# A change to a kernel

A Trainium2 kernel in raw Bass. Each change is traced through the code before it is run; then its result is given, and at the end why.

## The inputs

From the reference program:

~~~python
kernel_name = 'mk_adaln_d1_jaxref_r8_2581e8'
~~~

The reference program's inputs, by name, type and shape:

~~~text
L0_attn_x: float32 [16, 512, 128]
L0_attn_Wq: float32 [128, 128]
L0_attn_bq: float32 [128]
L0_attn_Wk: float32 [128, 128]
L0_attn_bk: float32 [128]
L0_attn_Wv: float32 [128, 128]
L0_attn_bv: float32 [128]
L0_attn_Wo: float32 [128, 128]
L0_attn_bo: float32 [128]
L0_attn_ln_g: float32 [128]
L0_attn_ln_b: float32 [128]
L0_ffn_router_w: float32 [128, 8]
L0_ffn_w_in: float32 [8, 128, 128]
L0_ffn_b_in: float32 [8, 128]
L0_ffn_w_out: float32 [8, 128, 128]
L0_ffn_b_out: float32 [8, 128]
L0_c: float32 [16, 128]
L0_wmod: float32 [128, 768]
~~~

## The kernel

This version passes the check below. Parts that the changes do not touch are left out, as marked.

~~~python
from contextlib import ExitStack
import concourse.bass as bass
from concourse import mybir
F32 = mybir.dt.float32
F32R = mybir.dt.float32r
ALU = mybir.AluOpType
ACT = mybir.ActivationFunctionType
AX = mybir.AxisListType
P = 128
LN_EPS = 1e-5
GATE_MIN = 0.25
HEAD_DIM = 8
DMA = 16
def adaln_block(nc, x, Wq, bq, Wk, bk, Wv, bv, Wo, bo, ln_g, ln_b, router_w, w_in, b_in, w_out, b_out, c, wmod, out, gate_scratch, route_scratch):
    NB, NTOK, C = x.shape
    T = NTOK // P
    NE = router_w.shape[1]
    HEADS = C // HEAD_DIM
    NMOD = wmod.shape[1] // C
    ROW = 32
    U = 4
    ON_POOL = (1, 3)
    PARTS = 4
# ... lines 24 to 26 left out
    with ExitStack() as ctx:
        def sb(name, shape, dt=F32):
            return ctx.enter_context(nc.sbuf_tensor(name, shape, dt))
        def sem(name):
            return ctx.enter_context(nc.semaphore(name))
        ident = sb("ident", [P, P])
        ones_col = sb("ones_col", [P, 1])
        neg_half = sb("neg_half", [P, T])
        blockmask = sb("blockmask", [P, P])
        w_nat = sb("w_nat", [P, 4, P])
        wqv_hi = sb("wqv_hi", [P, 2, P], F32R)
        wqv_lo = sb("wqv_lo", [P, 2, P], F32R)
        wk_hi = sb("wk_hi", [P, P], F32R)
        wk_lo = sb("wk_lo", [P, P], F32R)
        woT = sb("woT", [P, P])
        wo_gain = sb("wo_gain", [P, P])
        NROW = NE + 3
        rows = sb("rows", [NROW, P])
        cols = sb("cols", [P, NROW])
        bo_bc = sb("bo_bc", [NB, P])
        bv_mask = sb("bv_mask", [P, P])
        bq_ld = sb("bq_ld", [33, P])
        bq_tmp = sb("bq_tmp", [33, P], F32R)
        bq_pad = sb("bq_pad", [P, P], F32R)
        bq_ones = sb("bq_ones", [P, P], F32R)
        bq_ones32 = sb("bq_ones32", [P, P])
        rw = sb("rw", [P, NE])
        win = sb("win", [P, NE, P])
        win_hi = sb("win_hi", [P, NE, P], F32R)
        win_lo = sb("win_lo", [P, NE, P], F32R)
        wout = sb("wout", [P, NE, P])
        bout_ld = sb("bout_ld", [2 * NE, P])
        bout_hi = sb("bout_hi", [P, P], F32R)
        bout_lo = sb("bout_lo", [P, P], F32R)
        c_sb = sb("c_sb", [NB, P])
        silu_c = sb("silu_c", [NB, P])
        silu_cT = sb("silu_cT", [P, NB])
        wmod_sb = sb("wmod_sb", [P, NMOD, P])
        modT = sb("modT", [P, NB, 5])
        gsign_b = sb("gsign_b", [P, NB])
        gabs_b = sb("gabs_b", [P, NB])
        gsign_a = sb("gsign_a", [NB, P])
        gabs_a = sb("gabs_a", [NB, P])
        ga_rows = sb("ga_rows", [NB, 2, P])
        lnb_bc = sb("lnb_bc", [P, NB])
        attn_const = sb("attn_const", [NB, P])
# ... lines 73 to 120 left out
        top2 = sb("top2", [P, T, 8])
# ... lines 122 to 129 left out
        gate2 = sb("gate2", [P, T, P])
# ... lines 131 to 136 left out
        pH = ctx.enter_context(nc.psum_tensor("pH", [P, 2, NTOK], F32))
        pC = ctx.enter_context(nc.psum_tensor("pC", [P, NTOK], F32))
        pY = ctx.enter_context(nc.psum_tensor("pY", [P, NTOK], F32))
        pB = ctx.enter_context(nc.psum_tensor("pB", [P, NTOK], F32))
        pQV = ctx.enter_context(nc.psum_tensor("pQV", [P, T, 2, P], F32))
        pA = ctx.enter_context(nc.psum_tensor("pA", [P, NTOK], F32))
        pQV_flat = pQV[:, :, :, :].rearrange("p t w c -> p (t w c)")
        pQT = pQV_flat[:, 0:NTOK]
        pS = pC[:, 0:P]
        pSSQ = pB[:, T * NE:T * NE + T]
        q_view = pQV[:, :, 0, :].rearrange("p t (h d) -> p t h d", d=HEAD_DIM)
        s = {n: sem(n) for n in (
            "x_loaded loads_a loads_b const_set const_ready silu_ready tr_w tr_small cols_ready w_hi_ready prep_w mm_mod prep_mod "
            "mm_const rows_ready gates_stored gates_loaded prep_v prep_b prep_c  "
            "st1_done mv1_done ve1_done rstd1_ready xn1_ready "
            "hT_done modA_ready h_ready hhi_ready hlo_ready kT_done kmax_done kbmax_done kshift_ready ek_exp kinv_ready qv_done qmax_done qs_ready v_ready "
            "eq_ready qsum_done qinv_ready qn_ready ekT_done ek_ready qT_done qT_ready state_done s1_done s2_done smean_done s_ready out_done "
# ... lines 154 to 157 left out
        ).split() + [f"part{j}_{half}" for j in range(PARTS) for half in range(2)]}
        def w(eng, name, value):
            if not (isinstance(value, int) and value <= 0):
                eng.wait_ge(s[name], value)
        def weighed(b, e):
            if e < 0:
                b, e = b - 1, e + NE
            mine = [i for i in range(NE) if (i in ON_POOL) == (e in ON_POOL)]
            return "vp_done" if e in ON_POOL else "v_done", len(mine) * b + mine.index(e) + 1
        LOADS_A = 12
        LOADS_B = 7
        N_FULL = NB - 4
        def run(eng, step):
            for b in (-4, -3, -2, -1, 0):
                step(b, b % 2)
            with eng.Fori(1, N_FULL - 2, 2) as i:
                step(i, 1)
                step(i + 1, 0)
            for b in range(N_FULL - 1, NB + 1):
                step(b, b % 2)
        def has(b, stage):
            return not isinstance(b, int) or 0 <= b + stage < NB
        block = ctx.enter_context(nc.Block())
        @block.sync
        def _(sp):
            sp.dma_start(x_all[:, 0, :, :], x_v[0]).then_inc(s["x_loaded"], DMA)
            def spread_mod_gates():
                sp.wait_ge(s["rows_ready"], 3)
                sp.dma_start(gate_scratch, ga_rows[:, :, :].rearrange("b w c -> b (w c)")).then_inc(s["gates_stored"], DMA)
                sp.wait_ge(s["gates_stored"], DMA)
                sp.dma_start(gates[:, :, :, :].rearrange("p b w c -> p (b w c)"),
                             gate_scratch.rearrange("(a b) n -> a (b n)", a=1).to_broadcast([P, NB * 2 * P])).then_inc(s["gates_loaded"], DMA)
            def step(b, par):
                nxt = (par + 1) % 2
                if has(b, 5):
                    sp.wait_ge(s["x_loaded"], DMA * (b + 5))
                    sp.dma_start(x_all[:, b + 5, :, :], x_v[b + 5]).then_inc(s["x_loaded"], DMA)
                if isinstance(b, int) and b == -3:
                    spread_mod_gates()
                if has(b, -1):
                    sp.wait_ge(s["out_ready"], b)
                    sp.dma_start(out_v[b - 1], x_all[:, b - 1, :, :]).then_inc(s["stored"], DMA)
                if has(b, 1):
                    sp.wait_ge(s["gf_ready"], b + 2)
                    sp.dma_start(route_scratch[nxt], gate_rows[ROW:ROW + NE, :]).then_inc(s["row_stored"], DMA)
                    sp.wait_ge(s["row_stored"], DMA * (b + 2))
                    for j in range(PARTS):
                        es = slice(j * NE // PARTS, (j + 1) * NE // PARTS)
                        sp.dma_start(gate_bc[:, nxt, es, :].rearrange("p e n -> p (e n)"),
                                     route_scratch[nxt, es, :].rearrange("(a e) n -> a (e n)", a=1).to_broadcast([P, NE // PARTS * NTOK])
                                     ).then_inc(s[f"part{j}_{nxt}"], DMA)
            run(sp, step)
            sp.wait_ge(s["stored"], DMA * NB)
        @block.gpsimd
        def _(pool):
            pool.memset(ident[:, :], 0.0).then_inc(s["const_set"], 1)
            pool.memset(blockmask[:, :], 1.0).then_inc(s["const_set"], 1)
            pool.memset(neg_half[:, :], -0.5)
            pool.memset(ones_col[:, :], 1.0)
            pool.memset(gate2[:, :, :], 0.0)
            pool.memset(top2[:, :, :], 3.0e38).then_inc(s["const_set"], 1)
            pool.wait_ge(s["const_set"], 1)
            pool.affine_select(out=ident[:, :], in_=ident[:, :], compare_op=ALU.not_equal, fill=1.0, base=0,
                               pattern=[[-1, P]], channel_multiplier=1).then_inc(s["const_ready"], 1)
            pool.wait_ge(s["const_set"], 2)
            bm = blockmask[:, :].rearrange("p (h d) -> p h d", d=HEAD_DIM)
            pool.affine_select(out=bm, in_=bm, compare_op=ALU.is_ge, fill=0.0, base=0,
                               pattern=[[-HEAD_DIM, HEADS], [0, HEAD_DIM]], channel_multiplier=1).then_inc(s["const_set"], 1)
            pool.wait_ge(s["const_set"], 4)
            pool.affine_select(out=bm, in_=bm, compare_op=ALU.is_ge, fill=0.0, base=HEAD_DIM - 1,
                               pattern=[[HEAD_DIM, HEADS], [0, HEAD_DIM]], channel_multiplier=-1).then_inc(s["const_ready"], 1)
            def rstd_L(n):
                pool.wait_ge(s["ve1_done"], n + 1)
                pool.tensor_tensor(rstd1[:, :], ve1[:, :], neg_half[:, :], ALU.pow).then_inc(s["rstd1_ready"], 1)
            def mod_A(n):
                pool.tensor_copy(modA[:, :], modT[:, n, 0:2]).then_inc(s["modA_ready"], 1)
            def mod_B(n, par):
                w(pool, "h2hi_ready", n - 1)
                pool.tensor_copy(modB[:, par, :], modT[:, n, 2:4]).then_inc(s["modB_ready"], 1)
            def mod_G(b, par):
                w(pool, "yg_ready", b - 1)
                pool.tensor_copy(modG[:, par, :], modT[:, b, 4:5]).then_inc(s["modG_ready"], 1)
            def gated_const(n):
                pool.tensor_tensor(x_all[:, n, :, :], x_all[:, n, :, :],
                                   gates[:, n, 1, :].unsqueeze(1).to_broadcast([P, T, P]), ALU.add).then_inc(s["xg_ready"], 1)
                pool.tensor_tensor(wog[:, :], wo_gain[:, :], gates[:, n, 0, :], ALU.mult).then_inc(s["wog_ready"], 1)
            def rstd_O(n):
                pool.wait_ge(s["veo_done"], n + 1)
                pool.tensor_tensor(rstd_o[:, :], ve_o[:, :], neg_half[:, :], ALU.pow).then_inc(s["rstdo_ready"], 1)
            def h2_low(n, par):
                pool.wait_ge(s["h2hi_ready"], n + 1)
                pool.tensor_tensor(h2_lo[:, par, :], h2[:, :], h2_hi[:, par, :].bitcast(F32), ALU.subtract).then_inc(s["h2lo_ready"], 1)
            def weigh(b, par, e):
                pool.wait_ge(s["gelu_done"], NE * b + e + 1)
                pool.wait_ge(s[f"part{e * PARTS // NE}_{par}"], DMA // 2 * (b + 2 - par))
                w(pool, "mm2_done", NE * b + e - U + 1)
                pool.tensor_tensor(v[:, e % U, :], u[:, e % U, :], gate_bc[:, par, e, :], ALU.mult).then_inc(s["vp_done"], 1)
            def rstd_B(n):
                pool.wait_ge(s["ve2_done"], n + 1)
                pool.tensor_tensor(rstd2[:, :], ve2[:, :], neg_half[:, :], ALU.pow).then_inc(s["rstd2_ready"], 1)
            def step(b, par):
                Y, M, B, A2, A1, L = (has(b, k) for k in range(-1, 5))
                nxt = (par + 1) % 2
                if isinstance(b, int) and b == -3:
                    pool.wait_ge(s["prep_mod"], 5)
                if isinstance(b, int) and b == -2:
                    pool.wait_ge(s["gates_loaded"], DMA)
                    pool.wait_ge(s["prep_c"], 1)
                if B:
                    mod_B(b + 1, nxt)
                if M:
                    mod_G(b, par)
                if A1:
                    mod_A(b + 3)
                if L:
                    rstd_L(b + 4)
                if A2:
                    gated_const(b + 2)
                if M:
                    weigh(b, par, 1)
                if B:
                    h2_low(b + 1, nxt)
                if M:
                    weigh(b, par, 3)
                if A2:
                    rstd_O(b + 2)
                    rstd_B(b + 2)
            run(pool, step)
        @block.scalar
        def _(act):
            la, lb = s["loads_a"], s["loads_b"]
            act.dma_start(c_sb[:, :], c).then_inc(la, DMA)
            act.dma_start(wmod_sb[:, :, :], wmod.rearrange("k (j c) -> k j c", j=NMOD)).then_inc(la, DMA)
            for j, wt in enumerate((Wq, Wv, Wk, Wo)):
                act.dma_start(w_nat[:, j, :], wt).then_inc(la, DMA)
            act.dma_start(rows[0:NE, :], b_in).then_inc(la, DMA)
            for j, r in enumerate((bk, ln_g, ln_b)):
                act.dma_start(rows[NE + j:NE + j + 1, :], r.rearrange("(a n) -> a n", a=1)).then_inc(la, DMA)
            act.dma_start(bo_bc[:, :], bo.rearrange("(a n) -> a n", a=1).to_broadcast([NB, P])).then_inc(la, DMA)
            act.dma_start(bv_mask[:, :], bv.rearrange("(a n) -> a n", a=1).to_broadcast([P, P])).then_inc(la, DMA)
            act.dma_start(bq_ld[0:1, :], bq.rearrange("(a n) -> a n", a=1)).then_inc(lb, DMA)
            act.dma_start(bq_ld[32:33, :], bq.rearrange("(a n) -> a n", a=1)).then_inc(lb, DMA)
            act.dma_start(rw[:, :], router_w).then_inc(lb, DMA)
            act.dma_start(win[:, :, :], w_in.rearrange("e d h -> d e h")).then_inc(lb, DMA)
            act.dma_start(wout[:, :, :], w_out.rearrange("e h d -> h e d")).then_inc(lb, DMA)
            act.dma_start(bout_ld[0:NE, :], b_out).then_inc(lb, DMA)
            act.dma_start(bout_ld[NE:2 * NE, :], b_out).then_inc(lb, DMA)
            act.wait_ge(la, DMA * LOADS_A)
            act.activation(silu_c[:, :], c_sb[:, :], ACT.Silu).then_inc(s["silu_ready"], 1)
            act.wait_ge(s["tr_w"], 4)
            act.activation(wqv_hi[:, :, :].rearrange("p a c -> p (a c)"), pQT[:, 0:2 * P], ACT.Copy).then_inc(s["w_hi_ready"], 1)
            act.activation(wk_hi[:, :], pQT[:, 2 * P:3 * P], ACT.Copy).then_inc(s["w_hi_ready"], 1)
            act.activation(woT[:, :], pQT[:, 3 * P:4 * P], ACT.Copy).then_inc(s["w_hi_ready"], 1)
            act.wait_ge(lb, DMA * LOADS_B)
            act.activation(win_hi[:, :, :], win[:, :, :], ACT.Copy).then_inc(s["w_hi_ready"], 1)
            def h_evac(n):
                act.wait_ge(s["hT_done"], n + 1)
                act.wait_ge(s["modA_ready"], n + 1)
                act.activation(h[:, :], pA[:, :], ACT.Identity, bias=modA[:, 1:2], scale=modA[:, 0:1]).then_inc(s["h_ready"], 1)
                act.activation(h_hi[:, :], pA[:, :], ACT.Identity, bias=modA[:, 1:2], scale=modA[:, 0:1]).then_inc(s["hhi_ready"], 1)
            def h2_evac(n, par):
                act.wait_ge(s["h2T_done"], n + 1)
                act.wait_ge(s["modB_ready"], n + 1)
                w(act, "h2lo_ready", n)
                act.activation(h2[:, :], pB[:, :], ACT.Identity, bias=modB[:, par, 1:2], scale=modB[:, par, 0:1]).then_inc(s["h2_ready"], 1)
                act.activation(h2_hi[:, par, :], pB[:, :], ACT.Identity, bias=modB[:, par, 1:2], scale=modB[:, par, 0:1]).then_inc(s["h2hi_ready"], 1)
            def exp_k(n):
                act.wait_ge(s["kshift_ready"], n + 1)
                act.activation(ekT[:, :], pA[:, :], ACT.Exp, bias=kshift[:, 0:1], accum_out=ksum[:, :]).then_inc(s["ek_exp"], 1)
            def exp_q(n):
                act.wait_ge(s["qs_ready"], n + 1)
# ... lines 329 to 332 left out
            def ek_evac(n):
                act.wait_ge(s["ekT_done"], n + 1)
                act.activation(ek[:, :, :].rearrange("p t c -> p (t c)"), pA[:, :], ACT.Copy).then_inc(s["ek_ready"], 1)
            def qT_evac(n):
                act.wait_ge(s["qT_done"], n + 1)
                act.activation(qT[:, :], pQT, ACT.Copy).then_inc(s["qT_ready"], 1)
            def v_evac(n):
                act.wait_ge(s["qs_ready"], n + 1)
                act.activation(v_sb[:, :, :], pQV[:, :, 1, :], ACT.Copy).then_inc(s["v_ready"], 1)
            def outT_evac(n):
                act.wait_ge(s["out_done"], n + 1)
                act.activation(sq[:, :], pC[:, :], ACT.Square).then_inc(s["sq_ready"], 1)
                act.activation(outT[:, :], pC[:, :], ACT.Copy).then_inc(s["outT_ready"], 1)
            def gateT_evac(n, par):
                act.wait_ge(s["gateT_done"], n + 1)
                w(act, "row_stored", DMA * n)
                act.activation(gate_rows[ROW:ROW + NE, :], pB[ROW:ROW + NE, :], ACT.Copy).then_inc(s["gf_ready"], 1)
                act.activation(gateT[:, par, :], pB[:, :], ACT.Copy).then_inc(s["gateT_ready"], 1)
            def gelu(b, e):
                act.wait_ge(s["mm1_done"], NE * b + e + 1)
                w(act, *weighed(b, e - U))
                act.activation(u[:, e % U, :], pH[:, e % 2, :], ACT.Gelu_apprx_tanh, bias=cols[:, e:e + 1]).then_inc(s["gelu_done"], 1)
            def y_gate(b, par):
                act.wait_ge(s["mm2_done"], NE * (b + 1))
                act.wait_ge(s["modG_ready"], b + 1)
                act.activation(yg[:, :], pY[:, :], ACT.Copy, scale=modG[:, par, 0:1]).then_inc(s["yg_ready"], 1)
            def step(b, par):
                Y, M, B, A2, A1, L = (has(b, k) for k in range(-1, 5))
                nxt = (par + 1) % 2
                if M:
                    gelu(b, 0)
                if A1:
                    h_evac(b + 3)
                if B:
                    h2_evac(b + 1, nxt)
                if M:
                    gelu(b, 1)
                if Y:
                    y_gate(b - 1, nxt)
                if M:
                    gelu(b, 2)
                if A2:
                    outT_evac(b + 2)
                if M:
                    gelu(b, 3)
                if B:
                    exp_router(b + 1)
                if A1:
                    exp_k(b + 3)
                    exp_q(b + 3)
                    v_evac(b + 3)
                if M:
                    gelu(b, 4)
                    gelu(b, 5)
                if B:
                    gateT_evac(b + 1, nxt)
                if A1:
                    ek_evac(b + 3)
                if M:
                    gelu(b, 6)
                    gelu(b, 7)
                if A1:
                    qT_evac(b + 3)
            run(act, step)
        @block.tensor
        def _(pe):
            mm = pe.matmul
            pe.wait_ge(s["const_ready"], 1)
            pe.wait_ge(s["loads_a"], DMA * LOADS_A)
            for j in range(4):
                pe.transpose(pQT[:, j * P:(j + 1) * P], w_nat[:, j, :], ident[:, :]).then_inc(s["tr_w"], 1)
            pe.transpose(pA[:, 0:NROW], rows[:, :], ident[0:NROW, 0:NROW]).then_inc(s["tr_small"], 1)
            pe.wait_ge(s["silu_ready"], 1)
            pe.transpose(pH[:, 0, 0:NB], silu_c[:, :], ident[0:NB, 0:NB]).then_inc(s["tr_small"], 1)
            pe.wait_ge(s["cols_ready"], 3)
            for i, j in enumerate((1, 0, 4, 3, 5)):
                mm(pB[:, i * NB:(i + 1) * NB], wmod_sb[:, j, :], silu_cT[:, :], start=True, stop=True)
            mm(pY[0:NB, 0:P], silu_cT[:, :], wmod_sb[:, 2, :], start=True, stop=True)
            pe.wait_ge(s["w_hi_ready"], 3)
            mm(pY[0:NB, P:2 * P], lnb_bc[:, :], woT[:, :], start=True, stop=True).then_inc(s["mm_mod"], 1)
            pe.wait_ge(s["prep_w"], 7)
            def hT(n):
                pe.wait_ge(s["xn1_ready"], T * (n + 1))
                w(pe, "ek_ready", n)
# ... lines 417 to 419 left out
            def kT(n):
                pe.wait_ge(s["hlo_ready"], n + 1)
                mm(pA[:, :], wk_hi[:, :], h_hi[:, :], start=True, stop=False)
                mm(pA[:, :], wk_lo[:, :], h_hi[:, :], start=False, stop=False)
                mm(pA[:, :], wk_hi[:, :], h_lo[:, :], start=False, stop=True).then_inc(s["kT_done"], 1)
            def qv(n):
                w(pe, "qT_ready", n)
# ... lines 427 to 515 left out
            def step(b, par):
                Y, M, B, A2, A1, L = (has(b, k) for k in range(-1, 5))
                nxt = (par + 1) % 2
                if M:
                    hidden(b, par, 0)
                if Y:
                    combine(b - 1, nxt, 6)
                if A1:
                    hT(b + 3)
                if B:
                    h2T(b + 1)
                if M:
                    hidden(b, par, 1)
                if Y:
                    combine(b - 1, nxt, 7)
                if A2:
                    state(b + 2)
                if M:
                    hidden(b, par, 2)
                if B:
                    logits(b + 1)
                if A1:
                    kT(b + 3)
                if M:
                    combine(b, par, 0)
                if A2:
                    attend(b + 2)
                if M:
                    hidden(b, par, 3)
                if A1:
                    qv(b + 3)
                if M:
                    combine(b, par, 1)
                    hidden(b, par, 4)
                if A2:
                    ssq(b + 2)
                    project(b + 2)
                if M:
                    combine(b, par, 2)
                if Y:
                    y_turn(b - 1)
                if M:
                    hidden(b, par, 5)
                    combine(b, par, 3)
                if A1:
                    ek_back(b + 3)
                if B:
                    gate_turn(b + 1)
                if M:
                    hidden(b, par, 6)
                    combine(b, par, 4)
                    hidden(b, par, 7)
                if A1:
                    q_turn(b + 3)
                if M:
                    combine(b, par, 5)
            run(pe, step)
        @block.vector
        def _(dve):
            dve.memset(bq_pad[:, :].bitcast(F32), 0.0)
            dve.memset(bq_ones32[:, :], 0.0)
            dve.memset(bout_hi[:, :].bitcast(F32), 0.0)
            dve.memset(bout_lo[:, :].bitcast(F32), 0.0).then_inc(s["prep_v"], 1)
            dve.wait_ge(s["prep_v"], 1)
            dve.memset(bq_ones32[0:1, :], 1.0)
            dve.memset(bq_ones32[32:33, :], 1.0).then_inc(s["prep_v"], 1)
            dve.wait_ge(s["prep_v"], 2)
            dve.tensor_copy(bq_ones[:, :], bq_ones32[:, :]).then_inc(s["prep_w"], 1)
            dve.wait_ge(s["tr_small"], 1)
            dve.tensor_copy(cols[:, :], pA[:, 0:NROW]).then_inc(s["cols_ready"], 1)
            dve.wait_ge(s["cols_ready"], 1)
            dve.tensor_copy(lnb_bc[:, :], cols[:, NE + 2:NE + 3].to_broadcast([P, NB])).then_inc(s["cols_ready"], 1)
            dve.wait_ge(s["tr_small"], 2)
            dve.tensor_copy(silu_cT[:, :], pH[:, 0, 0:NB]).then_inc(s["cols_ready"], 1)
            dve.wait_ge(s["w_hi_ready"], 3)
            dve.tensor_tensor(wqv_lo[:, :, :].rearrange("p a c -> p (a c)"), pQT[:, 0:2 * P],
                              wqv_hi[:, :, :].rearrange("p a c -> p (a c)").bitcast(F32), ALU.subtract).then_inc(s["prep_w"], 1)
            dve.tensor_tensor(wk_lo[:, :], pQT[:, 2 * P:3 * P], wk_hi[:, :].bitcast(F32), ALU.subtract).then_inc(s["prep_w"], 1)
            dve.tensor_scalar(wo_gain[:, :], woT[:, :], cols[:, NE + 1:NE + 2], None, ALU.mult).then_inc(s["prep_c"], 1)
            dve.wait_ge(s["mm_mod"], 1)
            pmod = pB[:, 0:5 * NB].rearrange("p (i b) -> p i b", b=NB)
            for i, plus in enumerate((1.0, 0.0, 1.0, 0.0)):
                dve.tensor_scalar(modT[:, :, i], pmod[:, i, :], plus, None, ALU.add).then_inc(s["prep_mod"], 1)
            def hold_gate(sign, mag, src, dst, done):
                dve.tensor_scalar(sign, src, 0.0, 2.0, ALU.is_ge, ALU.mult)
                dve.tensor_copy(mag, src).then_inc(s["prep_v"], 1)
                hold_gate.count += 1
                dve.wait_ge(s["prep_v"], hold_gate.count)
                dve.scalar_tensor_tensor(out=mag, in0=mag, scalar=-1.0, in1=src, op0=ALU.mult, op1=ALU.max).then_inc(s["prep_v"], 1)
                hold_gate.count += 1
                dve.wait_ge(s["prep_v"], hold_gate.count)
                dve.tensor_scalar(mag, mag, GATE_MIN, None, ALU.max).then_inc(s["prep_v"], 1)
                hold_gate.count += 1
                dve.wait_ge(s["prep_v"], hold_gate.count)
                dve.scalar_tensor_tensor(out=dst, in0=sign, scalar=-1.0, in1=mag, op0=ALU.add, op1=ALU.mult).then_inc(s[done], 1)
            hold_gate.count = 2
            hold_gate(gsign_b[:, :], gabs_b[:, :], pmod[:, 4, :], modT[:, :, 4], "prep_mod")
            hold_gate(gsign_a[:, :], gabs_a[:, :], pY[0:NB, 0:P], ga_rows[:, 0, :], "rows_ready")
            dve.tensor_tensor(attn_const[:, :], pY[0:NB, P:2 * P], bo_bc[:, :], ALU.add).then_inc(s["rows_ready"], 1)
            dve.wait_ge(s["rows_ready"], 2)
            dve.tensor_tensor(ga_rows[:, 1, :], ga_rows[:, 0, :], attn_const[:, :], ALU.mult).then_inc(s["rows_ready"], 1)
            dve.wait_ge(s["const_ready"], 2)
            dve.wait_ge(s["loads_a"], DMA * LOADS_A)
            dve.tensor_tensor(bv_mask[:, :], bv_mask[:, :], blockmask[:, :], ALU.mult).then_inc(s["prep_b"], 1)
            dve.wait_ge(s["loads_b"], DMA * LOADS_B)
            dve.tensor_copy(bq_pad[0:1, :], bq_ld[0:1, :]).then_inc(s["prep_w"], 1)
            dve.tensor_copy(bq_tmp[32:33, :], bq_ld[32:33, :])
            dve.tensor_copy(bout_hi[0:2 * NE, :], bout_ld[:, :]).then_inc(s["prep_v"], 1)
            dve.wait_ge(s["prep_v"], hold_gate.count + 1)
            dve.tensor_tensor(bq_pad[32:33, :], bq_ld[32:33, :], bq_tmp[32:33, :].bitcast(F32), ALU.subtract).then_inc(s["prep_w"], 1)
            dve.tensor_tensor(bout_lo[0:2 * NE, :], bout_ld[:, :], bout_hi[0:2 * NE, :].bitcast(F32), ALU.subtract).then_inc(s["prep_w"], 1)
            dve.wait_ge(s["w_hi_ready"], 4)
            dve.tensor_tensor(win_lo[:, :, :], win[:, :, :], win_hi[:, :, :].bitcast(F32), ALU.subtract).then_inc(s["prep_w"], 1)
            dve.wait_ge(s["prep_b"], 1)
            def x_here(n):
                dve.wait_ge(s["x_loaded"], DMA * (n + 1))
            def ln1_stats(n):
                for t in range(T):
                    dve.bn_stats(st1[:, t, :], x_all[:, n, t, :]).then_inc(s["st1_done"], 1)
            def ln1_stats_here(n):
                dve.wait_ge(s["st1_done"], T * n + T)
            def ln1_var(n):
                for t in range(T):
                    dve.bn_aggr(mv1[:, t, :], st1[:, t, :]).then_inc(s["mv1_done"], 1)
                dve.wait_ge(s["mv1_done"], T * n + T)
                dve.tensor_scalar(ve1[:, :], mv1[:, :, 1], LN_EPS, None, ALU.add).then_inc(s["ve1_done"], 1)
            def ln1_apply(n):
                dve.wait_ge(s["rstd1_ready"], n + 1)
                w(dve, "hT_done", n)
                for t in range(T):
                    dve.tensor_scalar(xn1[:, t, :], x_all[:, n, t, :], mv1[:, t, 0:1], rstd1[:, t:t + 1],
                                      ALU.subtract, ALU.mult).then_inc(s["xn1_ready"], 1)
            def h_low(n):
                dve.wait_ge(s["hhi_ready"], n + 1)
                dve.tensor_tensor(h_lo[:, :], h[:, :], h_hi[:, :].bitcast(F32), ALU.subtract).then_inc(s["hlo_ready"], 1)
            def k_max(n):
                dve.wait_ge(s["kT_done"], n + 1)
                dve.tensor_reduce(kmax[:, :], pA[:, :], AX.X, ALU.max).then_inc(s["kmax_done"], 1)
                dve.wait_ge(s["kmax_done"], n + 1)
                dve.tensor_tensor(kbmax[:, :], kmax[:, :], cols[:, NE:NE + 1], ALU.add).then_inc(s["kbmax_done"], 1)
                dve.wait_ge(s["kbmax_done"], n + 1)
                dve.tensor_tensor(kshift[:, :], cols[:, NE:NE + 1], kbmax[:, :], ALU.subtract).then_inc(s["kshift_ready"], 1)
            def q_shift(n):
                dve.wait_ge(s["qv_done"], n + 1)
                dve.tensor_reduce(qmax[:, :].rearrange("p (t h) -> p t h", t=T), q_view, AX.X, ALU.max).then_inc(s["qmax_done"], 1)
                dve.wait_ge(s["qmax_done"], n + 1)
                dve.tensor_tensor(qs[:, :, :].rearrange("p (t h) d -> p t h d", t=T), q_view,
                                  qmax[:, :].rearrange("p (t h) -> p t h", t=T).unsqueeze(3).to_broadcast([P, T, HEADS, HEAD_DIM]),
                                  ALU.subtract).then_inc(s["qs_ready"], 1)
            def q_sum(n):
                dve.wait_ge(s["eq_ready"], n + 1)
                dve.tensor_reduce(qsum[:, :], eq[:, :, :], AX.X, ALU.add).then_inc(s["qsum_done"], 1)
                dve.wait_ge(s["qsum_done"], n + 1)
                dve.reciprocal(qinv[:, :], qsum[:, :]).then_inc(s["qinv_ready"], 1)
            def q_norm(n):
                dve.wait_ge(s["qinv_ready"], n + 1)
                dve.tensor_tensor(qn[:, :, :], eq[:, :, :], qinv[:, :].unsqueeze(2).to_broadcast([P, T * HEADS, HEAD_DIM]),
                                   ALU.mult).then_inc(s["qn_ready"], 1)
            def k_inv(n):
                dve.wait_ge(s["ek_exp"], n + 1)
# ... lines 676 to 758 left out
            def step(b, par):
                Y, M, B, A2, A1, L = (has(b, k) for k in range(-1, 5))
                nxt = (par + 1) % 2
                if L:
                    x_here(b + 4)
                if Y:
                    weigh(b - 1, nxt, 7)
                if L:
                    ln1_stats(b + 4)
                    ln1_stats_here(b + 4)
                if A1:
                    h_low(b + 3)
                if L:
                    ln1_var(b + 4)
                if M:
                    weigh(b, par, 0)
                if A2:
                    state_out(b + 2)
                if L:
                    ln1_apply(b + 4)
                if B:
                    route(b + 1)
                if A1:
                    k_max(b + 3)
                if M:
                    weigh(b, par, 2)
                if A1:
                    q_shift(b + 3)
                if A2:
                    out_var(b + 2)
                if B:
                    gates_out(b + 1)
                if A2:
                    residual1(b + 2)
                    x1_here(b + 2)
                if Y:
                    residual2(b - 1)
                if A1:
                    k_inv(b + 3)
                if M:
                    weigh(b, par, 4)
                if A2:
                    ln2_stats(b + 2)
                    ln2_stats_here(b + 2)
                if A1:
                    q_sum(b + 3)
                    q_norm(b + 3)
                if A2:
                    ln2_var(b + 2)
                if M:
                    weigh(b, par, 5)
                    weigh(b, par, 6)
                if A2:
                    ln2_apply(b + 2)
            run(dve, step)
_INS = ["L0_attn_x", "L0_attn_Wq", "L0_attn_bq", "L0_attn_Wk", "L0_attn_bk", "L0_attn_Wv", "L0_attn_bv", "L0_attn_Wo",
        "L0_attn_bo", "L0_attn_ln_g", "L0_attn_ln_b", "L0_ffn_router_w", "L0_ffn_w_in", "L0_ffn_b_in", "L0_ffn_w_out",
        "L0_ffn_b_out", "L0_c", "L0_wmod"]
def kernel(**inputs):
# ... lines 818 to 822 left out
    for name in _INS:
        a = np.ascontiguousarray(inputs[name])
        arrays[f"in_{name}"] = a
        args.append(nc.dram_tensor(f"in_{name}", a.shape, mybir.dt.from_np(a.dtype), kind="ExternalInput").ap())
    x_shape = arrays["in_L0_attn_x"].shape
    out = nc.dram_tensor("out", x_shape, F32, kind="ExternalOutput").ap()
    gate_scratch = nc.dram_tensor("gate_scratch", (x_shape[0], 2 * P), F32, kind="Internal").ap()
    route_scratch = nc.dram_tensor("route_scratch", (2, arrays["in_L0_ffn_router_w"].shape[1], 4 * P), F32, kind="Internal").ap()
# ... lines 831 to 834 left out
~~~

## The check

Each version is built for the chip and then run in the instruction-level simulator with its race detector on. The run must end, and the outputs must be finite and agree with the reference within bounds. A version can fail by a data race, a semaphore race, a deadlock, NaN or inf, wrong values, a read of memory that it has not written, or a refusal by the build. The simulator fills memory that was never written with NaN and refuses most reads of bytes that still belong to an earlier tile. The race detector takes semaphore waits and drains, with what follows from them, as order. Queue order serves between TensorE's matmuls and transposes, except in the row-tile case below; on another engine it does not order a compute instruction's write after an earlier compute instruction's read, whatever the distance. It also counts as data races, when nothing orders them, two engines on one PSUM bank and 32-partition quadrant, reads included; two matmuls from different row tiles of one tiling mode into one bank and quadrant; and two Pool instructions in which different Q7 cores both read or both write the same 16 partitions, the cores being counted from each operand's start partition. A wait on an engine's compute instruction covers its earlier compute instructions. Most reads of SBUF or PSUM bytes last written under another tensor's name are refused, padding included.

## Change 1, to the kernel above

~~~diff
--- before.py
+++ after.py
@@ -146,8 +146,9 @@
         pSSQ = pB[:, T * NE:T * NE + T]
         q_view = pQV[:, :, 0, :].rearrange("p t (h d) -> p t h d", d=HEAD_DIM)
         s = {n: sem(n) for n in (
-            "x_loaded loads_a loads_b const_set const_ready silu_ready tr_w tr_small cols_ready w_hi_ready prep_w mm_mod prep_mod "
-            "mm_const rows_ready gates_stored gates_loaded prep_v prep_b prep_c  "
+            "x_loaded c_loaded w_loaded rows_loaded bias_loaded experts_loaded const_set const_ready bq_set silu_ready tr_silu tr_w tr_rows siluT_ready cols_ready "
+            "w_hi_ready attn_w_ready wo_gain_ready bv_ready mm_mod mm_ga prep_mod gate_steps ga_ready gates_stored gates_loaded "
+            "win_hi_ready bout_hi_ready expert_w_ready "
             "st1_done mv1_done ve1_done rstd1_ready xn1_ready "
             "hT_done modA_ready h_ready hhi_ready hlo_ready kT_done kmax_done kbmax_done kshift_ready ek_exp kinv_ready qv_done qmax_done qs_ready v_ready "
             "eq_ready qsum_done qinv_ready qn_ready ekT_done ek_ready qT_done qT_ready state_done s1_done s2_done smean_done s_ready out_done "
@@ -164,12 +165,12 @@
                 b, e = b - 1, e + NE
             mine = [i for i in range(NE) if (i in ON_POOL) == (e in ON_POOL)]
             return "vp_done" if e in ON_POOL else "v_done", len(mine) * b + mine.index(e) + 1
-        LOADS_A = 12
-        LOADS_B = 7
         N_FULL = NB - 4
-        def run(eng, step):
+        def run(eng, step, after={}):
             for b in (-4, -3, -2, -1, 0):
                 step(b, b % 2)
+                if b in after:
+                    after[b]()
             with eng.Fori(1, N_FULL - 2, 2) as i:
                 step(i, 1)
                 step(i + 1, 0)
@@ -181,8 +182,10 @@
         @block.sync
         def _(sp):
             sp.dma_start(x_all[:, 0, :, :], x_v[0]).then_inc(s["x_loaded"], DMA)
+            for j, wt in enumerate((Wq, Wv, Wk, Wo)):
+                sp.dma_start(w_nat[:, j, :], wt).then_inc(s["w_loaded"], DMA)
             def spread_mod_gates():
-                sp.wait_ge(s["rows_ready"], 3)
+                sp.wait_ge(s["ga_ready"], 3)
                 sp.dma_start(gate_scratch, ga_rows[:, :, :].rearrange("b w c -> b (w c)")).then_inc(s["gates_stored"], DMA)
                 sp.wait_ge(s["gates_stored"], DMA)
                 sp.dma_start(gates[:, :, :, :].rearrange("p b w c -> p (b w c)"),
@@ -210,22 +213,23 @@
             sp.wait_ge(s["stored"], DMA * NB)
         @block.gpsimd
         def _(pool):
-            pool.memset(ident[:, :], 0.0).then_inc(s["const_set"], 1)
-            pool.memset(blockmask[:, :], 1.0).then_inc(s["const_set"], 1)
             pool.memset(neg_half[:, :], -0.5)
             pool.memset(ones_col[:, :], 1.0)
-            pool.memset(gate2[:, :, :], 0.0)
-            pool.memset(top2[:, :, :], 3.0e38).then_inc(s["const_set"], 1)
+            pool.memset(ident[:, :], 0.0).then_inc(s["const_set"], 1)
             pool.wait_ge(s["const_set"], 1)
             pool.affine_select(out=ident[:, :], in_=ident[:, :], compare_op=ALU.not_equal, fill=1.0, base=0,
                                pattern=[[-1, P]], channel_multiplier=1).then_inc(s["const_ready"], 1)
-            pool.wait_ge(s["const_set"], 2)
-            bm = blockmask[:, :].rearrange("p (h d) -> p h d", d=HEAD_DIM)
-            pool.affine_select(out=bm, in_=bm, compare_op=ALU.is_ge, fill=0.0, base=0,
-                               pattern=[[-HEAD_DIM, HEADS], [0, HEAD_DIM]], channel_multiplier=1).then_inc(s["const_set"], 1)
-            pool.wait_ge(s["const_set"], 4)
-            pool.affine_select(out=bm, in_=bm, compare_op=ALU.is_ge, fill=0.0, base=HEAD_DIM - 1,
-                               pattern=[[HEAD_DIM, HEADS], [0, HEAD_DIM]], channel_multiplier=-1).then_inc(s["const_ready"], 1)
+            def masks():
+                pool.memset(blockmask[:, :], 1.0).then_inc(s["const_set"], 1)
+                pool.wait_ge(s["const_set"], 2)
+                bm = blockmask[:, :].rearrange("p (h d) -> p h d", d=HEAD_DIM)
+                pool.affine_select(out=bm, in_=bm, compare_op=ALU.is_ge, fill=0.0, base=0,
+                                   pattern=[[-HEAD_DIM, HEADS], [0, HEAD_DIM]], channel_multiplier=1).then_inc(s["const_set"], 1)
+                pool.wait_ge(s["const_set"], 3)
+                pool.affine_select(out=bm, in_=bm, compare_op=ALU.is_ge, fill=0.0, base=HEAD_DIM - 1,
+                                   pattern=[[HEAD_DIM, HEADS], [0, HEAD_DIM]], channel_multiplier=-1).then_inc(s["const_ready"], 1)
+                pool.memset(gate2[:, :, :], 0.0)
+                pool.memset(top2[:, :, :], 3.0e38).then_inc(s["const_ready"], 1)
             def rstd_L(n):
                 pool.wait_ge(s["ve1_done"], n + 1)
                 pool.tensor_tensor(rstd1[:, :], ve1[:, :], neg_half[:, :], ALU.pow).then_inc(s["rstd1_ready"], 1)
@@ -259,10 +263,12 @@
                 Y, M, B, A2, A1, L = (has(b, k) for k in range(-1, 5))
                 nxt = (par + 1) % 2
                 if isinstance(b, int) and b == -3:
-                    pool.wait_ge(s["prep_mod"], 5)
+                    pool.wait_ge(s["prep_mod"], 4)
                 if isinstance(b, int) and b == -2:
                     pool.wait_ge(s["gates_loaded"], DMA)
-                    pool.wait_ge(s["prep_c"], 1)
+                    pool.wait_ge(s["wo_gain_ready"], 1)
+                if isinstance(b, int) and b == 0:
+                    pool.wait_ge(s["prep_mod"], 5)
                 if B:
                     mod_B(b + 1, nxt)
                 if M:
@@ -282,34 +288,32 @@
                 if A2:
                     rstd_O(b + 2)
                     rstd_B(b + 2)
-            run(pool, step)
+            run(pool, step, after={-4: masks})
         @block.scalar
         def _(act):
-            la, lb = s["loads_a"], s["loads_b"]
-            act.dma_start(c_sb[:, :], c).then_inc(la, DMA)
-            act.dma_start(wmod_sb[:, :, :], wmod.rearrange("k (j c) -> k j c", j=NMOD)).then_inc(la, DMA)
-            for j, wt in enumerate((Wq, Wv, Wk, Wo)):
-                act.dma_start(w_nat[:, j, :], wt).then_inc(la, DMA)
-            act.dma_start(rows[0:NE, :], b_in).then_inc(la, DMA)
+            act.dma_start(c_sb[:, :], c).then_inc(s["c_loaded"], DMA)
+            act.dma_start(wmod_sb[:, :, :], wmod.rearrange("k (j c) -> k j c", j=NMOD)).then_inc(s["c_loaded"], DMA)
+            act.dma_start(rows[0:NE, :], b_in).then_inc(s["rows_loaded"], DMA)
             for j, r in enumerate((bk, ln_g, ln_b)):
-                act.dma_start(rows[NE + j:NE + j + 1, :], r.rearrange("(a n) -> a n", a=1)).then_inc(la, DMA)
-            act.dma_start(bo_bc[:, :], bo.rearrange("(a n) -> a n", a=1).to_broadcast([NB, P])).then_inc(la, DMA)
-            act.dma_start(bv_mask[:, :], bv.rearrange("(a n) -> a n", a=1).to_broadcast([P, P])).then_inc(la, DMA)
-            act.dma_start(bq_ld[0:1, :], bq.rearrange("(a n) -> a n", a=1)).then_inc(lb, DMA)
-            act.dma_start(bq_ld[32:33, :], bq.rearrange("(a n) -> a n", a=1)).then_inc(lb, DMA)
-            act.dma_start(rw[:, :], router_w).then_inc(lb, DMA)
-            act.dma_start(win[:, :, :], w_in.rearrange("e d h -> d e h")).then_inc(lb, DMA)
-            act.dma_start(wout[:, :, :], w_out.rearrange("e h d -> h e d")).then_inc(lb, DMA)
-            act.dma_start(bout_ld[0:NE, :], b_out).then_inc(lb, DMA)
-            act.dma_start(bout_ld[NE:2 * NE, :], b_out).then_inc(lb, DMA)
-            act.wait_ge(la, DMA * LOADS_A)
+                act.dma_start(rows[NE + j:NE + j + 1, :], r.rearrange("(a n) -> a n", a=1)).then_inc(s["rows_loaded"], DMA)
+            for row in (0, 32):
+                act.dma_start(bq_ld[row:row + 1, :], bq.rearrange("(a n) -> a n", a=1)).then_inc(s["bias_loaded"], DMA)
+            act.dma_start(bo_bc[:, :], bo.rearrange("(a n) -> a n", a=1).to_broadcast([NB, P])).then_inc(s["bias_loaded"], DMA)
+            act.dma_start(bv_mask[:, :], bv.rearrange("(a n) -> a n", a=1).to_broadcast([P, P])).then_inc(s["bias_loaded"], DMA)
+            act.dma_start(rw[:, :], router_w).then_inc(s["experts_loaded"], DMA)
+            act.dma_start(win[:, :, :], w_in.rearrange("e d h -> d e h")).then_inc(s["experts_loaded"], DMA)
+            act.dma_start(wout[:, :, :], w_out.rearrange("e h d -> h e d")).then_inc(s["experts_loaded"], DMA)
+            for row in (0, NE):
+                act.dma_start(bout_ld[row:row + NE, :], b_out).then_inc(s["experts_loaded"], DMA)
+            act.wait_ge(s["c_loaded"], DMA * 2)
             act.activation(silu_c[:, :], c_sb[:, :], ACT.Silu).then_inc(s["silu_ready"], 1)
             act.wait_ge(s["tr_w"], 4)
             act.activation(wqv_hi[:, :, :].rearrange("p a c -> p (a c)"), pQT[:, 0:2 * P], ACT.Copy).then_inc(s["w_hi_ready"], 1)
             act.activation(wk_hi[:, :], pQT[:, 2 * P:3 * P], ACT.Copy).then_inc(s["w_hi_ready"], 1)
             act.activation(woT[:, :], pQT[:, 3 * P:4 * P], ACT.Copy).then_inc(s["w_hi_ready"], 1)
-            act.wait_ge(lb, DMA * LOADS_B)
-            act.activation(win_hi[:, :, :], win[:, :, :], ACT.Copy).then_inc(s["w_hi_ready"], 1)
+            def expert_parts():
+                act.wait_ge(s["experts_loaded"], DMA * 5)
+                act.activation(win_hi[:, :, :], win[:, :, :], ACT.Copy).then_inc(s["win_hi_ready"], 1)
             def h_evac(n):
                 act.wait_ge(s["hT_done"], n + 1)
                 act.wait_ge(s["modA_ready"], n + 1)
@@ -393,24 +397,30 @@
                     gelu(b, 7)
                 if A1:
                     qT_evac(b + 3)
-            run(act, step)
+            run(act, step, after={-3: expert_parts})
         @block.tensor
         def _(pe):
             mm = pe.matmul
             pe.wait_ge(s["const_ready"], 1)
-            pe.wait_ge(s["loads_a"], DMA * LOADS_A)
+            pe.wait_ge(s["silu_ready"], 1)
+            pe.transpose(pH[:, 0, 0:NB], silu_c[:, :], ident[0:NB, 0:NB]).then_inc(s["tr_silu"], 1)
+            pe.wait_ge(s["w_loaded"], DMA * 4)
             for j in range(4):
                 pe.transpose(pQT[:, j * P:(j + 1) * P], w_nat[:, j, :], ident[:, :]).then_inc(s["tr_w"], 1)
-            pe.transpose(pA[:, 0:NROW], rows[:, :], ident[0:NROW, 0:NROW]).then_inc(s["tr_small"], 1)
-            pe.wait_ge(s["silu_ready"], 1)
-            pe.transpose(pH[:, 0, 0:NB], silu_c[:, :], ident[0:NB, 0:NB]).then_inc(s["tr_small"], 1)
-            pe.wait_ge(s["cols_ready"], 3)
+            pe.wait_ge(s["rows_loaded"], DMA * 4)
+            pe.transpose(pC[:, 0:NROW], rows[:, :], ident[0:NROW, 0:NROW]).then_inc(s["tr_rows"], 1)
+            pe.wait_ge(s["siluT_ready"], 1)
             for i, j in enumerate((1, 0, 4, 3, 5)):
-                mm(pB[:, i * NB:(i + 1) * NB], wmod_sb[:, j, :], silu_cT[:, :], start=True, stop=True)
+                m = mm(pB[:, i * NB:(i + 1) * NB], wmod_sb[:, j, :], silu_cT[:, :], start=True, stop=True)
+            m.then_inc(s["mm_mod"], 1)
             mm(pY[0:NB, 0:P], silu_cT[:, :], wmod_sb[:, 2, :], start=True, stop=True)
+            pe.wait_ge(s["cols_ready"], 2)
             pe.wait_ge(s["w_hi_ready"], 3)
-            mm(pY[0:NB, P:2 * P], lnb_bc[:, :], woT[:, :], start=True, stop=True).then_inc(s["mm_mod"], 1)
-            pe.wait_ge(s["prep_w"], 7)
+            mm(pY[0:NB, P:2 * P], lnb_bc[:, :], woT[:, :], start=True, stop=True).then_inc(s["mm_ga"], 1)
+            pe.wait_ge(s["attn_w_ready"], 5)
+            def experts_here():
+                pe.wait_ge(s["experts_loaded"], DMA * 5)
+                pe.wait_ge(s["expert_w_ready"], 2)
             def hT(n):
                 pe.wait_ge(s["xn1_ready"], T * (n + 1))
                 w(pe, "ek_ready", n)
@@ -569,64 +579,69 @@
                     q_turn(b + 3)
                 if M:
                     combine(b, par, 5)
-            run(pe, step)
+            run(pe, step, after={-2: experts_here})
         @block.vector
         def _(dve):
             dve.memset(bq_pad[:, :].bitcast(F32), 0.0)
-            dve.memset(bq_ones32[:, :], 0.0)
             dve.memset(bout_hi[:, :].bitcast(F32), 0.0)
-            dve.memset(bout_lo[:, :].bitcast(F32), 0.0).then_inc(s["prep_v"], 1)
-            dve.wait_ge(s["prep_v"], 1)
+            dve.memset(bout_lo[:, :].bitcast(F32), 0.0)
+            dve.memset(bq_ones32[:, :], 0.0).then_inc(s["bq_set"], 1)
+            dve.wait_ge(s["bq_set"], 1)
             dve.memset(bq_ones32[0:1, :], 1.0)
-            dve.memset(bq_ones32[32:33, :], 1.0).then_inc(s["prep_v"], 1)
-            dve.wait_ge(s["prep_v"], 2)
-            dve.tensor_copy(bq_ones[:, :], bq_ones32[:, :]).then_inc(s["prep_w"], 1)
-            dve.wait_ge(s["tr_small"], 1)
-            dve.tensor_copy(cols[:, :], pA[:, 0:NROW]).then_inc(s["cols_ready"], 1)
-            dve.wait_ge(s["cols_ready"], 1)
-            dve.tensor_copy(lnb_bc[:, :], cols[:, NE + 2:NE + 3].to_broadcast([P, NB])).then_inc(s["cols_ready"], 1)
-            dve.wait_ge(s["tr_small"], 2)
-            dve.tensor_copy(silu_cT[:, :], pH[:, 0, 0:NB]).then_inc(s["cols_ready"], 1)
-            dve.wait_ge(s["w_hi_ready"], 3)
-            dve.tensor_tensor(wqv_lo[:, :, :].rearrange("p a c -> p (a c)"), pQT[:, 0:2 * P],
-                              wqv_hi[:, :, :].rearrange("p a c -> p (a c)").bitcast(F32), ALU.subtract).then_inc(s["prep_w"], 1)
-            dve.tensor_tensor(wk_lo[:, :], pQT[:, 2 * P:3 * P], wk_hi[:, :].bitcast(F32), ALU.subtract).then_inc(s["prep_w"], 1)
-            dve.tensor_scalar(wo_gain[:, :], woT[:, :], cols[:, NE + 1:NE + 2], None, ALU.mult).then_inc(s["prep_c"], 1)
-            dve.wait_ge(s["mm_mod"], 1)
+            dve.memset(bq_ones32[32:33, :], 1.0).then_inc(s["bq_set"], 1)
+            dve.wait_ge(s["bq_set"], 2)
+            dve.tensor_copy(bq_ones[:, :], bq_ones32[:, :]).then_inc(s["attn_w_ready"], 1)
             pmod = pB[:, 0:5 * NB].rearrange("p (i b) -> p i b", b=NB)
-            for i, plus in enumerate((1.0, 0.0, 1.0, 0.0)):
-                dve.tensor_scalar(modT[:, :, i], pmod[:, i, :], plus, None, ALU.add).then_inc(s["prep_mod"], 1)
             def hold_gate(sign, mag, src, dst, done):
                 dve.tensor_scalar(sign, src, 0.0, 2.0, ALU.is_ge, ALU.mult)
-                dve.tensor_copy(mag, src).then_inc(s["prep_v"], 1)
+                dve.tensor_copy(mag, src).then_inc(s["gate_steps"], 1)
                 hold_gate.count += 1
-                dve.wait_ge(s["prep_v"], hold_gate.count)
-                dve.scalar_tensor_tensor(out=mag, in0=mag, scalar=-1.0, in1=src, op0=ALU.mult, op1=ALU.max).then_inc(s["prep_v"], 1)
+                dve.wait_ge(s["gate_steps"], hold_gate.count)
+                dve.scalar_tensor_tensor(out=mag, in0=mag, scalar=-1.0, in1=src, op0=ALU.mult, op1=ALU.max).then_inc(s["gate_steps"], 1)
                 hold_gate.count += 1
-                dve.wait_ge(s["prep_v"], hold_gate.count)
-                dve.tensor_scalar(mag, mag, GATE_MIN, None, ALU.max).then_inc(s["prep_v"], 1)
+                dve.wait_ge(s["gate_steps"], hold_gate.count)
+                dve.tensor_scalar(mag, mag, GATE_MIN, None, ALU.max).then_inc(s["gate_steps"], 1)
                 hold_gate.count += 1
-                dve.wait_ge(s["prep_v"], hold_gate.count)
+                dve.wait_ge(s["gate_steps"], hold_gate.count)
                 dve.scalar_tensor_tensor(out=dst, in0=sign, scalar=-1.0, in1=mag, op0=ALU.add, op1=ALU.mult).then_inc(s[done], 1)
-            hold_gate.count = 2
-            hold_gate(gsign_b[:, :], gabs_b[:, :], pmod[:, 4, :], modT[:, :, 4], "prep_mod")
-            hold_gate(gsign_a[:, :], gabs_a[:, :], pY[0:NB, 0:P], ga_rows[:, 0, :], "rows_ready")
-            dve.tensor_tensor(attn_const[:, :], pY[0:NB, P:2 * P], bo_bc[:, :], ALU.add).then_inc(s["rows_ready"], 1)
-            dve.wait_ge(s["rows_ready"], 2)
-            dve.tensor_tensor(ga_rows[:, 1, :], ga_rows[:, 0, :], attn_const[:, :], ALU.mult).then_inc(s["rows_ready"], 1)
-            dve.wait_ge(s["const_ready"], 2)
-            dve.wait_ge(s["loads_a"], DMA * LOADS_A)
-            dve.tensor_tensor(bv_mask[:, :], bv_mask[:, :], blockmask[:, :], ALU.mult).then_inc(s["prep_b"], 1)
-            dve.wait_ge(s["loads_b"], DMA * LOADS_B)
-            dve.tensor_copy(bq_pad[0:1, :], bq_ld[0:1, :]).then_inc(s["prep_w"], 1)
-            dve.tensor_copy(bq_tmp[32:33, :], bq_ld[32:33, :])
-            dve.tensor_copy(bout_hi[0:2 * NE, :], bout_ld[:, :]).then_inc(s["prep_v"], 1)
-            dve.wait_ge(s["prep_v"], hold_gate.count + 1)
-            dve.tensor_tensor(bq_pad[32:33, :], bq_ld[32:33, :], bq_tmp[32:33, :].bitcast(F32), ALU.subtract).then_inc(s["prep_w"], 1)
-            dve.tensor_tensor(bout_lo[0:2 * NE, :], bout_ld[:, :], bout_hi[0:2 * NE, :].bitcast(F32), ALU.subtract).then_inc(s["prep_w"], 1)
-            dve.wait_ge(s["w_hi_ready"], 4)
-            dve.tensor_tensor(win_lo[:, :, :], win[:, :, :], win_hi[:, :, :].bitcast(F32), ALU.subtract).then_inc(s["prep_w"], 1)
-            dve.wait_ge(s["prep_b"], 1)
+            hold_gate.count = 0
+            def attention_parts():
+                dve.wait_ge(s["tr_silu"], 1)
+                dve.tensor_copy(silu_cT[:, :], pH[:, 0, 0:NB]).then_inc(s["siluT_ready"], 1)
+                dve.wait_ge(s["tr_rows"], 1)
+                dve.tensor_copy(cols[:, :], pC[:, 0:NROW]).then_inc(s["cols_ready"], 1)
+                dve.wait_ge(s["cols_ready"], 1)
+                dve.tensor_copy(lnb_bc[:, :], cols[:, NE + 2:NE + 3].to_broadcast([P, NB])).then_inc(s["cols_ready"], 1)
+                dve.wait_ge(s["mm_mod"], 1)
+                for i, plus in enumerate((1.0, 0.0, 1.0, 0.0)):
+                    dve.tensor_scalar(modT[:, :, i], pmod[:, i, :], plus, None, ALU.add).then_inc(s["prep_mod"], 1)
+                dve.wait_ge(s["w_hi_ready"], 3)
+                dve.tensor_tensor(wqv_lo[:, :, :].rearrange("p a c -> p (a c)"), pQT[:, 0:2 * P],
+                                  wqv_hi[:, :, :].rearrange("p a c -> p (a c)").bitcast(F32), ALU.subtract).then_inc(s["attn_w_ready"], 1)
+                dve.tensor_tensor(wk_lo[:, :], pQT[:, 2 * P:3 * P], wk_hi[:, :].bitcast(F32), ALU.subtract).then_inc(s["attn_w_ready"], 1)
+                dve.wait_ge(s["bias_loaded"], DMA * 4)
+                dve.tensor_copy(bq_tmp[32:33, :], bq_ld[32:33, :]).then_inc(s["bq_set"], 1)
+                dve.tensor_copy(bq_pad[0:1, :], bq_ld[0:1, :]).then_inc(s["attn_w_ready"], 1)
+                dve.wait_ge(s["bq_set"], 3)
+                dve.tensor_tensor(bq_pad[32:33, :], bq_ld[32:33, :], bq_tmp[32:33, :].bitcast(F32), ALU.subtract).then_inc(s["attn_w_ready"], 1)
+                dve.tensor_scalar(wo_gain[:, :], woT[:, :], cols[:, NE + 1:NE + 2], None, ALU.mult).then_inc(s["wo_gain_ready"], 1)
+                dve.wait_ge(s["mm_ga"], 1)
+                hold_gate(gsign_a[:, :], gabs_a[:, :], pY[0:NB, 0:P], ga_rows[:, 0, :], "ga_ready")
+                dve.tensor_tensor(attn_const[:, :], pY[0:NB, P:2 * P], bo_bc[:, :], ALU.add).then_inc(s["ga_ready"], 1)
+                dve.wait_ge(s["ga_ready"], 2)
+                dve.tensor_tensor(ga_rows[:, 1, :], ga_rows[:, 0, :], attn_const[:, :], ALU.mult).then_inc(s["ga_ready"], 1)
+            def state_parts():
+                dve.wait_ge(s["const_ready"], 3)
+                dve.tensor_tensor(bv_mask[:, :], bv_mask[:, :], blockmask[:, :], ALU.mult).then_inc(s["bv_ready"], 1)
+                hold_gate(gsign_b[:, :], gabs_b[:, :], pmod[:, 4, :], modT[:, :, 4], "prep_mod")
+                dve.wait_ge(s["bv_ready"], 1)
+            def expert_parts():
+                dve.wait_ge(s["experts_loaded"], DMA * 5)
+                dve.tensor_copy(bout_hi[0:2 * NE, :], bout_ld[:, :]).then_inc(s["bout_hi_ready"], 1)
+                dve.wait_ge(s["win_hi_ready"], 1)
+                dve.tensor_tensor(win_lo[:, :, :], win[:, :, :], win_hi[:, :, :].bitcast(F32), ALU.subtract).then_inc(s["expert_w_ready"], 1)
+                dve.wait_ge(s["bout_hi_ready"], 1)
+                dve.tensor_tensor(bout_lo[0:2 * NE, :], bout_ld[:, :], bout_hi[0:2 * NE, :].bitcast(F32), ALU.subtract).then_inc(s["expert_w_ready"], 1)
             def x_here(n):
                 dve.wait_ge(s["x_loaded"], DMA * (n + 1))
             def ln1_stats(n):
@@ -810,7 +825,7 @@
                     weigh(b, par, 6)
                 if A2:
                     ln2_apply(b + 2)
-            run(dve, step)
+            run(dve, step, after={-4: attention_parts, -3: state_parts, -2: expert_parts})
 _INS = ["L0_attn_x", "L0_attn_Wq", "L0_attn_bq", "L0_attn_Wk", "L0_attn_bk", "L0_attn_Wv", "L0_attn_bv", "L0_attn_Wo",
         "L0_attn_bo", "L0_attn_ln_g", "L0_attn_ln_b", "L0_ffn_router_w", "L0_ffn_w_in", "L0_ffn_b_in", "L0_ffn_w_out",
         "L0_ffn_b_out", "L0_c", "L0_wmod"]
~~~

### Trace

1. The hunks in order.
- Semaphore names: `loads_a`, `loads_b`, `tr_small`, `prep_w`, `rows_ready`, `prep_v`, `prep_b`, `prep_c`, `mm_const` go and narrower ones come.
- `run` gains `after`.
- SP takes the four `w_nat` loads and waits on `ga_ready`.
- Pool: `neg_half` and `ones_col` move first; `blockmask`, `gate2`, `top2` move into `masks` after step -4; the `prep_mod` wait splits into 4 at b=-3 and 5 at b=0.
- ACT: loads get separate semaphores; `win_hi` moves after step -3.
- PE: silu transpose first, `rows` transpose into pC instead of pA, `mm_mod` on the fifth pB matmul, `mm_ga` on pY, `experts_here` after -2.
- DVE: the preamble splits into `attention_parts` (-4), `state_parts` (-3), `expert_parts` (-2).

2. Which stages run when? `has` gives step(-4): L(0). Step(-3): A1(0), L(1). Step(-2): A2(0), A1(1), L(2). Step(-1): B(0) as well. Step(0): M(0). So attention weights are needed from -3, masks and gates from -2, router weights from -1, experts from 0.

3. Load counts. `c_loaded`: c and wmod, 2, waited `DMA * 2`. `w_loaded`: 4, waited 4. `rows_loaded`: b_in plus bk, ln_g, ln_b, 4, waited 4. `bias_loaded`: two bq rows, bo, bv, 4, waited 4. `experts_loaded`: rw, win, wout, two bout rows, 5, waited 5. Every wait is for the full sum, the only value that the Trainium skill (DMA: Bandwidth & Descriptors) accepts as all data landed.

4. Pool constants. Is `neg_half` visible to `rstd_L(0)`? Its memset precedes the ident memset, whose `const_set` 1 is waited. `ones_col` is covered too, and PE gets it with `const_ready` 1 from the affine_select. In `masks`: the blockmask memset makes `const_set` 2, waited; the first select makes 3, waited; the second makes `const_ready` 2; top2 makes 3, with gate2 before it. DVE waits `const_ready` 3 in `state_parts`. The old threshold 4 counted a top2 increment no longer on `const_set`, so 3 is consistent.

5. DVE preamble. The memsets of `bq_pad`, `bout_hi`, `bout_lo` precede the `bq_ones32` memset that raises `bq_set` to 1, waited, so later overwrites are ordered. The two row memsets give 2, waited before `bq_ones`. `bq_tmp` gives 3, waited before the subtract. `attn_w_ready`: bq_ones, wqv_lo, wk_lo, bq_pad row 0, bq_pad row 32, total 5, what PE waits for.

6. Step(-4) on DVE now runs before the attention weights. It waits `x_loaded` 16, then `rstd1_ready` 1. Pool issues `rstd_L(0)` before `masks` and before any `prep_mod` wait. No cycle there.

7. `attention_parts` against PE. DVE waits `tr_silu`; PE needs `const_ready` 1 and `silu_ready` 1, and ACT needs only c_loaded. PE next does tr_w and tr_rows, then waits `siluT_ready`, which DVE raises first. DVE raises `cols_ready` 1, waits it, raises 2, then waits `mm_mod`; PE does the five matmuls without needing cols. PE then waits `cols_ready` 2 and `w_hi_ready` 3; ACT reaches 3 after tr_w 4. DVE reaches `attn_w_ready` 5 before its `mm_ga` wait, and PE raises `mm_ga` before waiting for 5. It closes in either order.
`wmod_sb` is read by PE with no direct wait: ACT waited c_loaded before Silu and PE waited `silu_ready`, so it is transitively ordered.

8. PSUM banks in the preamble. With T=4, pQT is pQV's first bank. PE writes it, ACT reads after `tr_w` 4, DVE reads after `w_hi_ready` 3, and PE's `qv(0)` follows `attn_w_ready` 5. pC: DVE's `cols` copy precedes the increments of `attn_w_ready`, so a later PE write is behind it. pB: DVE reads after mm_mod while PE writes only pY. The Trainium skill's PSUM page asks for a guard by bank and quadrant, and each pair has one.

9. Delayed pY reads: `hold_gate(gsign_a…)` and `attn_const` come after `attn_w_ready` 5. Can PE overwrite pY meanwhile? PE's step(-3) has hT, kT, qv, ek_back, q_turn. `kT(0)` waits `hlo_ready` 1, raised by DVE `h_low(0)` after all of `attention_parts`. Only hT comes earlier, and `h_evac` reads its result from pA. Ordered.

10. Delayed pB read: `pmod[:, 4, :]` is read in `state_parts`, after step(-3). The next user of pB is `ssq(0)` into pSSQ in PE step(-2). It follows outT_evac(0), hence `out_done`, hence attend(0), which should need state_out(0), issued by DVE after `state_parts`. The bodies of state, attend, ssq and state_out are partly left out; pS is in pC. The remaining printed pB users are B stages, one step later. No printed line breaks this order.

11. modT. Pool's `mod_A(0)` waits prep_mod 4: columns 0 to 3 done. `mod_A(1)` in step(-2) may run beside DVE's write of `modT[:, :, 4]`; it reads offsets 5 and 6 while the write hits 4, 9, 14. The bytes are disjoint. `mod_B(0)` reads columns 2:4. `mod_G(0)` in step(0) comes after the wait for 5. Closed.

12. hold_gate counts: a fresh `gate_steps` from 0. The gsign_a call uses 1, 2, 3 and gsign_b uses 4, 5, 6, in DVE's build order. `ga_ready`: dst 1, attn_const 2, waited, second row 3, which SP waits. `bo_bc` was covered by `bias_loaded`.

13. `wo_gain` reads woT and cols after waits and raises `wo_gain_ready`, waited by Pool at -2 before `gated_const(0)`. That call changes `x_all[:, 0]`; DVE's earlier `ln1_apply(0)` read is covered by the same wait. bv_mask: loaded, masked after `const_ready` 3, and `bv_ready` waited before step(-2).

14. Experts. ACT raises `win_hi_ready` after -3; DVE waits it after -2; PE waits `expert_w_ready` 2 (win_lo, bout_lo) after -2. `bout_lo` waits `bout_hi_ready`. `rw` is first needed by logits(0) in step(-1), after PE's direct `experts_loaded` wait. ACT's win_hi needs no later PE work, so no deadlock. ACT's gelu reads `cols`, ordered by `kshift_ready` from DVE.

15. Could Pool stall step(-3)? It waits prep_mod 4, before any DVE wait on modA's result. `rstd_L(1)` waits `ve1_done` 2, which follows `h_low(0)`, which needs ACT's h_evac(0) and so `modA_ready` 1, raised before `rstd_L(1)`. SP issues x[1] at -4 and x[2] at -3 before the ga wait. `state_parts` needs `masks`, already issued. No cycle.

16. Removed names: no printed remaining line uses them; left-out lines cannot be checked. Semaphores grow from 20 to 29 on the changed lines, small beside the 256 on the core, of which some are reserved. No tensor is added.

17. Weighing: no fault was found. The riskiest new access is the late read of `pmod[:, 4, :]` against ssq's write in the same bank, closed by `state_parts` running before `state_out(0)` on DVE, with attend's wait unseen. A second, smaller risk is an unseen early reader of `blockmask`. The forecast is a pass.

Verdict before the run: it passes the check (chance of passing: 86 in 100).

### Result

The version passed the check.

## Why change 1 passed

A near version failed with a data race:

~~~text
RaceCondition: Single-core race (core 0)
READ(neg_half) without proper synchronization with prior op WRITE(neg_half) which is Pool instruction #6, but this READ is only synchronized with Pool instructions through #5.
Prior Instruction I-218 :  PL Memset out=[dt.float32@neg_half_set:[[4, 128], [1, 4]]] mode=Const constant=3204448256 
Current Instruction I-225 :  PL TensorTensor wait:S[ve1_done]>=1 out=[dt.float32@rstd1_set:[[4, 128], [1, 4]]] in=[dt.float32@ve1_set:[[4, 128], [1, 4]], dt.float32@neg_half_set:[[4, 128], [1, 4]]] op=AluOpType.pow  update:S[rstd1_ready]++1
~~~

From that version to this one:

~~~diff
--- before.py
+++ after.py
@@ -214,7 +214,7 @@
         @block.gpsimd
         def _(pool):
-            pool.memset(ident[:, :], 0.0).then_inc(s["const_set"], 1)
             pool.memset(neg_half[:, :], -0.5)
             pool.memset(ones_col[:, :], 1.0)
+            pool.memset(ident[:, :], 0.0).then_inc(s["const_set"], 1)
             pool.wait_ge(s["const_set"], 1)
             pool.affine_select(out=ident[:, :], in_=ident[:, :], compare_op=ALU.not_equal, fill=1.0, base=0,
~~~

The tightest place is Pool's first `rstd_L(0)`. It reads `neg_half` in step(-4), and `masks` now runs only after that step. Before change 1, the `top2` memset behind `neg_half` raised `const_set`, and `pool.wait_ge(s["const_set"], 4)` needed that increment, so it covered the constant before any step. After the change the only earlier wait on a Pool instruction is `pool.wait_ge(s["const_set"], 1)`, met by the `ident` memset.

In this version `pool.memset(neg_half[:, :], -0.5)` stands before that memset. By the check's stated rule, a wait on an engine's compute instruction covers its earlier compute instructions, so the write is ordered before the read. In the near version the `ident` memset came first. The message names I-218, the `neg_half` memset, as Pool instruction #6, while the read I-225 is synchronized only through #5, likely the `ident` memset. I-225's own wait, `S[ve1_done]>=1`, follows DVE work that does not depend on `neg_half`.

The GPSIMD page describes stale reads of partitions written by a different Q7 core. Here both operands cover 128 partitions, so each core would read what it wrote itself. Whether the near version would go wrong on a chip is not run.

The trace in hindsight. The forecast was right. Step 4 decided it: it asked whether `neg_half` is visible to `rstd_L(0)` and closed it with the memset order before `const_set` 1, the very order the near version lacks. The recount agrees: loads 2, 4, 4, 4 and 5; `attn_w_ready` 5; `const_ready` 3; semaphore names 20 and 29 on the changed lines. Step 10 rested on left-out bodies of attend, ssq, state and state_out. The pass shows that the checker found the late `pmod[:, 4, :]` read ordered, without showing which line does it, and that no early reader of `blockmask` raced. Step 17 ranked the pB read as riskiest and left `neg_half` out.

To carry over. When a kernel's setup is split and part of it is moved behind the first pipeline step, check for each constant that a compute instruction writes and that step reads that the write is, or precedes on its engine, a compute instruction whose increment is waited for before the read, unless a drain orders the two.
